# A change to a kernel

A Trainium2 kernel in raw Bass. Each change is traced through the code before it is run; then its result is given, and at the end why.

## The inputs

The reference program's inputs, by name, type and shape:

~~~text
x: float32 [32, 32, 128]
ctx_1024: float32 [32, 257, 128]
mask_1x1xSxS2_ik1: int32 [1, 1, 32, 257]
L0_xattn_Wq: float32 [128, 128]
L0_xattn_Wk: float32 [128, 128]
L0_xattn_Wv: float32 [128, 128]
L0_xattn_Wo: float32 [128, 128]
L0_xattn_bo: float32 [128]
L0_attn_q1_w: float32 [128, 128]
L0_attn_q1_b: float32 [128]
L0_attn_k1_w: float32 [128, 128]
L0_attn_k1_b: float32 [128]
L0_attn_k2_w: float32 [128, 128]
L0_attn_k2_b: float32 [128]
L0_attn_gw_w: float32 [8, 1]
L0_attn_gw_b: float32 [1]
L0_attn_sw_w: float32 [8, 1]
L0_attn_sw_b: float32 [1]
L0_attn_cp_w: float32 [128, 128]
L0_attn_cp_b: float32 [128]
L0_ffn_router_w: float32 [16, 128]
L0_ffn_bias: float32 [16]
L0_ffn_gate_w: float32 [16, 128, 128]
L0_ffn_up_w: float32 [16, 128, 128]
L0_ffn_down_w: float32 [16, 128, 128]
L0_ffn_sh_gate_w: float32 [128, 256]
L0_ffn_sh_up_w: float32 [128, 256]
L0_ffn_sh_down_w: float32 [256, 128]
L1_xattn_wq: float32 [128, 128]
L1_xattn_bq: float32 [128]
L1_xattn_wk: float32 [128, 128]
L1_xattn_bk: float32 [128]
L1_xattn_wv: float32 [128, 128]
L1_xattn_bv: float32 [128]
L1_xattn_wo: float32 [128, 128]
L1_xattn_bo: float32 [128]
L1_xattn_wnq: float32 [8, 8]
L1_xattn_bnq: float32 [8]
L1_xattn_wnk: float32 [8, 8]
L1_xattn_bnk: float32 [8]
L1_xattn_temperature: float32 [16, 1, 1]
L1_xattn_gamma: float32 [128]
L1_attn_w_qkv: float32 [384, 128]
L1_attn_w_proj: float32 [128, 128]
L1_attn_b_proj: float32 [128]
L1_attn_w_dwc: float32 [128, 3]
L1_attn_b_dwc: float32 [128]
L1_ffn_Wq: float32 [128, 128]
L1_ffn_routers: float32 [255, 128]
L1_ffn_leaf_keys: float32 [256, 128]
L1_ffn_leaf_values: float32 [256, 128]
L1_ffn_Wout_w: float32 [128, 128]
L1_ffn_Wout_b: float32 [128]
L2_attn_Wq: float32 [128, 128]
L2_attn_Wk: float32 [128, 128]
L2_attn_Wv: float32 [128, 128]
L2_attn_Wo: float32 [128, 128]
L2_attn_lambda_q1: float32 [8]
L2_attn_lambda_k1: float32 [8]
L2_attn_lambda_q2: float32 [8]
L2_attn_lambda_k2: float32 [8]
L2_ffn_Wg: float32 [128, 16]
L2_ffn_w1: float32 [16, 128, 512]
L2_ffn_w2: float32 [16, 512, 128]
L3_xattn_Wq: float32 [128, 128]
L3_xattn_b_q: float32 [128]
L3_xattn_Wk: float32 [128, 128]
L3_xattn_b_k: float32 [128]
L3_xattn_Wv: float32 [128, 128]
L3_xattn_b_v: float32 [128]
L3_xattn_Wo: float32 [128, 128]
L3_xattn_b_o: float32 [128]
L3_attn_Wk: float32 [128, 128]
L3_attn_Wq: float32 [128, 128]
L3_attn_Wv: float32 [128, 128]
L3_attn_Wo: float32 [128, 128]
L3_attn_bo: float32 [128]
L3_attn_kln_w: float32 [8]
L3_attn_kln_b: float32 [8]
L3_attn_qln_w: float32 [8]
L3_attn_qln_b: float32 [8]
L3_ffn_gate_w: float32 [128, 8]
L3_ffn_gate_b: float32 [8]
L3_ffn_w1: float32 [8, 128, 512]
L3_ffn_b1: float32 [8, 512]
L3_ffn_w2: float32 [8, 512, 128]
L3_ffn_b2: float32 [8, 128]
L3_ffn_ws1: float32 [128, 512]
L3_ffn_bs1: float32 [512]
L3_ffn_ws2: float32 [512, 128]
L3_ffn_bs2: float32 [128]
~~~

## The kernel

This version passes the check below. Parts that the changes do not touch are left out, as marked.

~~~python
from contextlib import ExitStack
import numpy as np
import concourse.bass as bass
from concourse import mybir
F32 = mybir.dt.float32
BF16 = mybir.dt.bfloat16
I32 = mybir.dt.int32
ALU = mybir.AluOpType
ACT = mybir.ActivationFunctionType
AX = mybir.AxisListType
P = 128
B, Q = 32, 32
T = B * Q
KEYS = 257
NT = T // P
HB = 512
HALVES = (0, 1)
# ... lines 18 to 57 left out
def constant_blocks():
# ... lines 59 to 67 left out
    blocks = {
# ... lines 69 to 86 left out
        "key_back": np.broadcast_to(np.arange(KEYS)[None, :] - 512.0, (P, KEYS)),
        "slot_iota": np.broadcast_to(np.arange(T)[None, :], (P, T)),
        "slot_of": p + P * np.arange(NT)[None, :],
        "until": p <= c,
        "before16": np.broadcast_to((np.arange(16)[None, :] < np.arange(16)[:, None]).reshape(1, 256), (P, 256)),
        "rest16": np.broadcast_to(15.0 - np.arange(16)[None, :], (P, 16)),
# ... lines 93 to 97 left out
        "expert_back": np.broadcast_to(np.arange(16)[None, :] - 64.0, (P, 16)),
    }
    return {k: np.ascontiguousarray(v, dtype=np.float32) for k, v in blocks.items()}
def part_selectors(n):
    r = np.arange(3 * n)[None, :, None] % n == np.arange(n)[:, None, None]
    return np.ascontiguousarray(np.broadcast_to(r, (n, 3 * n, P))).astype(mybir.dt.np(BF16))
# ... lines 104 to 110 left out
FAMILIES = {
# ... lines 112 to 124 left out
    "block_y": [(n + "_y", 4) for n in ("l0x", "l2a", "l3a")],
    "block_s_read": [(n + "_s_read", 4) for n in ("l0x", "l2a", "l3a")],
# ... lines 127 to 133 stand in the diff
    "operands_prepared": [("l0a_gb", 1), ("l2a_ls", 1)],
    "queries_ready": [("l0a_qp", 2), ("l1a_qf", 2), ("l2a_qrope", 2), ("l3a_qn", 2)],
# ... lines 136 to 138 left out
    "units_weighted": [("l0f_mix", 32), ("l3f_mix", 64)],
# ... lines 140 to 150 left out
    "summed": [("l1x_var", 2), ("l2a_var", 2)],
    "turned": [("l0a_tr", 4), ("l1f_t", 4), ("l2f_xt", 1)],
# ... lines 153 to 161 stand in the diff
    "counts_ready": [("l1a_num", 2), ("l2f_pre", 1)],
    "gates_multiplied": [("l1f_g", 4), ("l2f_row", 2)],
# ... lines 164 to 167 left out
    "second_masked": [("l0b_masked", 8), ("l2x_hit", 8)],
    "second_kept": [("l0b_pt", 4), ("l2x_sim", 8)],
# ... lines 170 to 179 stand in the diff
        ("ls", 2), ("el", 2), ("tl", 2), ("att", 5))},
}
# ... lines 182 to 187 left out
def build(nc, io):
    ctx = ExitStack()
    with ctx:
        def sb(name, shape, dt=F32):
            return ctx.enter_context(nc.sbuf_tensor(name, shape, dt))
        sems = {}
        def sem(name):
            name = FAMILY.get(name, (name, 0))[0]
            if name not in sems:
                sems[name] = ctx.enter_context(nc.semaphore(name))
            return sems[name]
        def since(name, n):
            return n + FAMILY.get(name, (name, 0))[1]
        ps = ctx.enter_context(nc.psum_tensor("ps", [P, 8, HB], F32))
# ... lines 202 to 204 left out
        X = sb("X", [P, T])
        XN = sb("XN", [P, T])
        SCRATCH = sb("SCRATCH", [P, 6, T])
        A0, A1, A2, A3, A4, A5 = (SCRATCH[:, i, :] for i in range(6))
        TOK = sb("TOK", [P, NT, P])
        CT32 = sb("CT32", [P, B, Q])
# ... lines 211 to 221 left out
        DIFF = sb("DIFF", [P, 2, 16, Q])
        ST = sb("ST", [P, 4, 64])
        def cst(name):
            a, n = CONST_COLS[name]
            return CST[:, a:a + n]
# ... lines 227 to 230 left out
        def half(x, h):
            return x[:, h * HB:(h + 1) * HB]
        def tile4(x, t):
            return x[:, t * P:(t + 1) * P].rearrange("p (b q) -> p b q", b=4)
        def over(x, axis, n):
            y = x.unsqueeze(axis)
            shape = list(y.shape)
            shape[axis] = n
            return y.broadcast_to(shape)
# ... lines 240 to 250 left out
        PX = sb("PX", [P, 2, 4, KEYS])
        CONVW = sb("CONVW", [P, 3])
        ROUT = sb("ROUT", [P, 255])
        WG2 = sb("WG2", [P, 16])
# ... lines 255 to 261 stand in the diff
            return m
        def inverse_tensor(pe, name, n, sq, mat, banks, between=None):
# ... lines 264 to 275 left out
            for h in HALVES:
                pe.wait_ge(sem(name + "_inv"), since(name + "_inv", 2 * n + h + 1))
                for t in range(4):
                    root = ROOT[:, h, t:t + 1].broadcast_to([P, P]) if k == 1 else half(sq, h)[:, t * P:(t + 1) * P]
                    m = pe.transpose(ps[:, banks[1] + h, t * P:(t + 1) * P], root, cst("ident"))
                m.then_inc(sem(name + "_spread"), 1)
        def inverse_scalar(act, name, n, mat, bank, eps):
            for h in HALVES:
                act.wait_ge(sem(name + "_var"), since(name + "_var", 2 * n + h + 1))
                w4 = 4 * P // GROUPS[mat]
                act.activation(ROOT[:, h, 0:w4], ps[:, bank + h, 0:w4], ACT.Sqrt, bias=eps).then_inc(sem(name + "_sd"), 1)
# ... lines 287 to 302 left out
        def norm_scalar(act, name, n, xc, sq, mat, eps, bank=0, between=None):
# ... lines 304 to 310 left out
            inverse_scalar(act, name, n, mat, bank + 2, eps)
            if between:
                between(1)
        def norm_vector(dve, name, n, src, xc, sq, mat, out, out_ready, bank=0, between=None):
            for h in HALVES:
                dve.wait_ge(sem(name + "_mean"), since(name + "_mean", 2 * n + h + 1))
                dve.tensor_tensor(half(xc, h), half(src, h), ps[:, bank + h, :], ALU.subtract).then_inc(sem(name + "_xc"), 1)
# ... lines 318 to 322 left out
            for h in HALVES:
                dve.wait_ge(sem(name + "_spread"), since(name + "_spread", 2 * n + h + 1))
                dve.tensor_tensor(half(out, h), half(xc, h), ps[:, bank + h, :], ALU.mult).then_inc(sem(out_ready), 1)
# ... lines 326 to 331 left out
        def project(pe, weight, src, banks, done, waits=()):
            for h in HALVES:
                for name, count in waits:
                    pe.wait_ge(sem(name), since(name, count + h))
                pe.matmul(ps[:, banks[h], :], weight, half(src, h), start=True, stop=True).then_inc(sem(done), 1)
# ... lines 337 to 395 left out
        def block_softmax_vector(dve, name, out):
            for u in range(PAIRS + 2):
                if u < PAIRS:
# ... lines 399 to 408 left out
                    dve.tensor_tensor(sm3, s3, over(mx3, 3, Q), ALU.subtract).then_inc(sem(name + "_s_read"), 1)
                if 1 <= u <= PAIRS:
# ... lines 411 to 413 left out
                    total, inv = ST[:, 1, 0:32], ST[:, 2, 0:32]
# ... lines 415 to 457 left out
        def heads_products(pe, masked, other, u, after=None):
# ... lines 459 to 462 left out
            for b in range(8):
                n = 8 * u + b
                for g in range(4):
                    m = pe.matmul(ps[:, g, b * Q:(b + 1) * Q], masked[32 * g:32 * g + 32, n, :],
                                  other[32 * g:32 * g + 32, n * Q:(n + 1) * Q], start=(after is None), stop=True,
                                  skip_group_check=True)
# ... lines 469 to 505 left out
        def heads_vector(dve, name, out):
            for u in range(PAIRS + 2):
                if u < PAIRS:
# ... lines 509 to 514 left out
                    dve.tensor_tensor(sm, s4, over(mx, 3, Q), ALU.subtract).then_inc(sem(name + "_s_read"), 1)
# ... lines 516 to 554 left out
        def l0x_scalar(act):
# ... lines 556 to 559 left out
            for h in HALVES:
                act.wait_ge(sem("l0x_k"), since("l0x_k", h + 1))
                act.copy(half(A3, h), ps[:, 6 + h, :]).then_inc(sem("l0x_kc"), 1)
# ... lines 563 to 568 left out
        def l0x_vector(dve):
# ... lines 570 to 573 left out
            dve.wait_ge(sem("ld_small"), since("ld_small", 16 * SMALL_LOADS))
# ... lines 575 to 600 left out
        RT = sb("RT", [P, 12, P])
        def half_tok(x, h):
            return x[:, 4 * h:4 * h + 4, :].rearrange("p t c -> p (t c)")
        def l0a_tensor(pe):
            def vtile(u):
                if u >= 2:
                    pe.wait_ge(sem("l0a_vs"), since("l0a_vs", u - 1))
                heads_values_tensor(pe, 4 + u % 2, XN, cst("ident"), u).then_inc(sem("l0a_hv"), 1)
# ... lines 609 to 627 left out
            pe.matmul(ps[:, 6, P:2 * P], cst("until_row"), RT[:, 0, :], start=True, stop=True).then_inc(sem("l0a_c"), 1)
# ... lines 629 to 639 left out
            for u in range(PAIRS + 2):
# ... lines 641 to 658 left out
                if 1 <= u <= PAIRS:
# ... lines 660 to 663 left out
                    heads_values_tensor(pe, 6 + n % 2, A1, cst("ident"), n).then_inc(sem("l0b_hv"), 1)
# ... lines 665 to 676 left out
        def l0a_scalar(act):
# ... lines 678 to 683 left out
            act.activation(RT[:, 0, :], ps[:, 6, 0:P], ACT.Sigmoid, bias=vec("L0_attn_gw_b")).then_inc(sem("l0a_gs"), 1)
# ... lines 685 to 688 left out
            act.activation(RT[:, 1, :], ps[:, 7, 0:P], ACT.Sigmoid, bias=vec("L0_attn_sw_b")).then_inc(sem("l0a_rs"), 1)
            act.wait_ge(sem("l0a_gmax"), since("l0a_gmax", 1))
            act.activation(RT[:, 0, :], RT[:, 0, :], ACT.Ln).then_inc(sem("l0a_ln"), 1)
            vtile(0)
            act.wait_ge(sem("l0a_cum"), since("l0a_cum", 1))
            act.activation(RT[:, 2, :], RT[:, 2, :], ACT.Exp).then_inc(sem("l0a_gc"), 1)
# ... lines 695 to 701 left out
        def l0a_vector(dve):
# ... lines 703 to 711 left out
            dve.tensor_scalar(RT[:, 0, :], RT[:, 0, :], 1e-6, None, ALU.max).then_inc(sem("l0a_gmax"), 1)
# ... lines 713 to 720 left out
            dve.tensor_scalar(RT[:, 2, :], ps[:, 6, P:2 * P], -30.0, 30.0, ALU.max, ALU.min).then_inc(sem("l0a_cum"), 1)
# ... lines 722 to 730 left out
            for h in HALVES:
                c = slice(64 * h, 64 * h + 64)
                dve.tensor_tensor(wide(half(A2, h)), over(RT[:, 4, c], 2, HD), over(RT[:, 1, c], 2, HD),
                                  ALU.mult).then_inc(sem("l0a_wide"), 1)
                dve.tensor_copy(wide(half_tok(TOK, h)), over(RT[:, 3, c], 2, HD)).then_inc(sem("l0a_wide"), 1)
# ... lines 736 to 755 left out
            for u in range(PAIRS + 2):
                if u < PAIRS:
                    keep(PTH[:, u % 2], "l0a", u)
                if 1 <= u <= PAIRS:
# ... lines 760 to 764 left out
                    dve.tensor_tensor(batches(A1[:, c])[:, :, 0:Q - 1], batches(XN[:, c])[:, :, 1:Q],
                                      batches(A2[:, c])[:, :, 0:Q - 1], ALU.subtract).then_inc(sem("l0a_et"), 1)
# ... lines 767 to 780 left out
            spread(pool, "l0b", A5, "l0a_k2s", 0, MASKEDB)
            spread(pool, "l0a", A3, "l0a_kp")
# ... lines 783 to 794 stand in the diff
            before = cst("before16").rearrange("p (j i) -> p j i", i=16)[:, 0:n, 0:n]
            dve.tensor_tensor(m, over(values, 2, n), over(values, 3, n), ALU.is_ge)
# ... lines 797 to 799 left out
            rows, cols = RT[:, 10, 0:NT * n].rearrange("p (t j) -> p t j", t=NT), RT[:, 11, 0:NT * n].rearrange("p (t j) -> p t j", t=NT)
            dve.tensor_reduce(rows, m, AX.X, ALU.add)
            dve.tensor_reduce(cols, m.rearrange("p t j i -> p t i j"), AX.X, ALU.add)
            dve.drain()
            dve.tensor_tensor(rows, rows, cols, ALU.subtract)
# ... lines 805 to 822 stand in the diff
        def route_tensor(pe, weight, n, bank=0, tiles=range(NT)):
# ... lines 824 to 840 stand in the diff
            def gate(e, h):
# ... lines 842 to 849 left out
            def gate_up(e):
                if e in (2, 10):
                    pe.wait_ge(sem("l0f_w%d" % (1 + e // 10)), since("l0f_w%d" % (1 + e // 10), 16))
# ... lines 853 to 864 stand in the diff
                        pe.wait_ge(sem("l0f_unit"), since("l0f_unit", 2 * e + h + 1))
                    else:
                        pe.wait_ge(sem("l0f_mix"), since("l0f_mix", 2 * e - 3 + h))
                    pe.matmul(ps[:, 6 + h, :], EW[:, e, 2, :], half(UNIT[:, e % UNITS], h), start=(e == 0), stop=(e == E0 - 1),
                              skip_group_check=True).then_inc(sem("l0f_down"), 1)
# ... lines 870 to 876 left out
            for e in range(2, LEAD + 1):
# ... lines 878 to 893 stand in the diff
            act.wait_ge(sem("l0f_logits"), since("l0f_logits", 2))
# ... lines 895 to 901 stand in the diff
                        act.wait_ge(sem("l0f_unit"), since("l0f_unit", 2 * e - 3 + h))
                    act.activation(half(SILU[:, e % 2], h), ps[:, h, :], ACT.Silu).then_inc(sem("l0f_silu"), 1)
                for h in HALVES:
                    act.wait_ge(sem("l0f_up"), since("l0f_up", 2 * e + h + 1))
                    act.copy(half(UP[:, e % 2], h), ps[:, 2 + h, :]).then_inc(sem("l0f_upc"), 1)
        def l0f_vector(dve):
            ln_vector(dve, 2)
            dve.tensor_copy(IDB[:], cst("ident"))
            dve.wait_ge(sem("l0f_scores"), since("l0f_scores", 1))
            scores, s = tiles(0), tiles(1)
            dve.tensor_tensor(s, scores, over(ROW[:, 0:16], 1, NT), ALU.add)
            dve.drain()
            four = RT[:, 1, :].rearrange("p (g a b) -> p g a b", a=2, b=2)
            hi, lo = (RT[:, k, 0:64].rearrange("p (g a) -> p g a", a=2) for k in (2, 3))
# ... lines 916 to 918 left out
            top, low, second = RT[:, 4, 0:32], RT[:, 5, 0:32], RT[:, 6, 0:32]
# ... lines 920 to 928 left out
            grank = tiles(7, 4)
            rank(dve, tiles(4, 4), grank, 4, big[:, 0:P])
            dve.tensor_scalar(grank, grank, 2.0, None, ALU.is_lt)
            dve.drain()
            s4 = RT[:, 1, :].rearrange("p (g e) -> p g e", e=4)
            masked = RT[:, 8, :].rearrange("p (g e) -> p g e", e=4)
            gate4 = over(RT[:, 7, 0:32], 2, 4)
            dve.tensor_tensor(masked, s4, gate4, ALU.mult)
            dve.drain()
            dve.tensor_scalar(RT[:, 7, 0:32], RT[:, 7, 0:32], 1.0, None, ALU.subtract)
# ... lines 939 to 941 left out
            chosen = tiles(9)
            rank(dve, tiles(8), chosen, 16, big)
            dve.tensor_scalar(chosen, chosen, 4.0, None, ALU.is_lt)
            dve.drain()
            dve.tensor_tensor(chosen, chosen, scores, ALU.mult)
            dve.drain()
            total = RT[:, 2, 0:NT]
            dve.tensor_reduce(total, chosen, AX.X, ALU.add)
            dve.drain()
            dve.tensor_scalar(total, total, 1e-20, None, ALU.add)
            dve.drain()
            dve.reciprocal(total, total)
# ... lines 954 to 964 stand in the diff
            for r in range(2):
                rows = slice(64 * r, 64 * r + 32)
                dve.tensor_copy(QUADS[rows], over(MBIAS[rows, 0:2 * P].rearrange("p (c k) -> p c k", c=2), 2, 4))
                dve.tensor_copy(MAXR[rows].rearrange("p k (h q) -> p k h q", h=8), over(over(cst("q_of")[rows], 1, 8), 1, 2))
            dve.tensor_tensor(ROWS[:], over(cst("eight_row"), 2, P), over(cst("head_row"), 1, 8), ALU.mult)
            for e in range(2, E0):
# ... lines 971 to 978 stand in the diff
        def l0f_gpsimd(pool):
            for e in range(E0):
# ... lines 981 to 987 left out
        def l0f_sync(sp):
            def experts(k, a, b):
                sp.dma_start(EW[:, a:b].rearrange("p e a n -> p e (a n)"),
                             io["l0f_w"][a:b].rearrange("e p c -> p e c")).then_inc(sem("l0f_w%d" % k), 16)
# ... lines 992 to 1000 stand in the diff
        VALL = part_of_turns(0, "p (b c) -> p b c", b=B, c=2 * P)
# ... lines 1002 to 1004 left out
        OUTS = PX[:].rearrange("p r g k -> p (r g k)")[:, 0:2 * HB].rearrange("p (r c) -> p r c", r=2)
        SUMS = PX[:].rearrange("p r g k -> p (r g k)")[:, 2 * HB:3 * HB].rearrange("p (r c) -> p r c", r=2)
        QUADS = sb("QUADS", [P, 2, 4, P], BF16)
        ROWS = sb("ROWS", [P, 8, P], BF16)
        MAXP = sb("MAXP", [P, 2, P], BF16)
        MAXR = sb("MAXR", [P, 2, 2 * P], BF16)
        NEGP = sb("NEGP", [P, 3, P], BF16)
        LEFTQ = sb("LEFTQ", [P, 16])
# ... lines 1013 to 1015 left out
        def ctx_loads(sp, n):
            for d in range(B // 2):
                if d >= RING:
                    sp.wait_ge(sem(n + "_kv"), since(n + "_kv", 2 * (d - RING) + 2))
                r = d % RING
                if n == "l3x" and d < RING:
                    sp.wait_ge(sem("l2f_y"), since("l2f_y", DUOS - RING + 1 + d))
                sp.dma_start(CB[:, 2 * r:2 * r + 2, :], io["ctx"][:, 2 * d:2 * d + 2, :]).then_inc(sem(n + "_c%d" % r), 16)
        def kv_tensor(pe, n, wk, wv, b):
            r, p = b % 8, b % 2
            if p == 0:
                pe.wait_ge(sem(n + "_c%d" % (r // 2)), since(n + "_c%d" % (r // 2), 16 * (b // 8) + 16))
# ... lines 1028 to 1069 left out
        def parts_gpsimd(pool, n, k):
# ... lines 1071 to 1074 left out
            left = LEFTQ[:].rearrange("p (b r s) -> p b r s", b=4, r=2)
            rows = MAXP[:, k % 2, :].rearrange("p (r z) -> p r z", r=2)[:, :, 32:56]
# ... lines 1077 to 1085 left out
            pool.tensor_copy(parts[:, 2], left).then_inc(sem(n + "_pt"), 1)
            pool.drain()
        def turn_tensor(pe, n, k):
            pe.wait_ge(sem(n + "_pt"), since(n + "_pt", k + 1))
            pe.wait_ge(sem(n + "_mx"), since(n + "_mx", min(4 * k + 5, B)))
            pe.matmul(ps[:, 0, 3 * P:4 * P], MAXP[:, k % 2, :], IDB[:], start=True, stop=True).then_inc(sem(n + "_tu"), 1)
        def turn_vector(dve, n, k):
            dve.wait_ge(sem(n + "_tu"), since(n + "_tu", k + 1))
            for r in range(2):
                rows = slice(64 * r + 32, 64 * r + 64)
# ... lines 1096 to 1098 left out
        def turned_tensor(pe, n, masked, b):
# ... lines 1100 to 1108 left out
            if masked:
                for c in range(2):
                    for r in range(2):
                        rows = slice(64 * r, 64 * r + 64)
                        m = pe.matmul(ps[:, 4 + r, c * 2 * P:(c + 1) * 2 * P], QUADS[rows, c, b % 4, :], MAXR[rows, b // 4 % 2, :],
                                      start=False, stop=True, skip_group_check=True)
            else:
                for r in range(2):
                    rows = slice(64 * r + 32, 64 * r + 64)
# ... lines 1118 to 1125 left out
        def values_tensor(pe, n, b):
            m, s = b // 2, b % 2 * P
            bank = 6 + m % 2
# ... lines 1129 to 1163 left out
        def product_gpsimd(pool, n):
            pool.wait_ge(sem(n + "_kev"), since(n + "_kev", B))
            pool.tensor_tensor(A0.rearrange("p (b q) -> p b q", q=Q), A1.rearrange("p (b q) -> p b q", q=Q),
                               KALL[:, :, KEYS - 1:KEYS].broadcast_to([P, B, Q]), ALU.mult).then_inc(sem(n + "_pr"), 1)
# ... lines 1168 to 1278 left out
                    last_tensor(pe, "l1x", w("L1_xattn_wv"), w("L1_xattn_wo"), "L1_xattn_bv")
                for b in range(*SEGMENTS[segment]):
                    kv_tensor(pe, "l1x", WNK[:], w("L1_xattn_wv"), b)
            ln_tensor(pe, 3, kv)
            project(pe, WNQ[:], XN, (2, 3), "l1x_qa", [("xn_ready", 7)])
            ctx_tensor(pe, "l1x", WNK[:], w("L1_xattn_wv"), True)
# ... lines 1285 to 1287 left out
            inverse_tensor(pe, "l1x", 0, A1, "mean", (2, 4))
# ... lines 1289 to 1336 left out
        CUBE = part_of_shared(2048, "p (x t c) -> p x t c", x=2, t=NT, c=P)
# ... lines 1338 to 1342 left out
        def l1a_tensor(pe):
# ... lines 1344 to 1389 left out
            for h in HALVES:
# ... lines 1391 to 1395 left out
                pe.matmul(out[:, :, 0:Q - 1], WCONV[:, 2, :], y[:, :, 1:Q], start=False, stop=True,
                          skip_group_check=True).then_inc(sem("l1a_out"), 1)
        def l1a_scalar(act):
# ... lines 1399 to 1402 left out
            for h in HALVES:
                squares(0, h, 2 * h + 1)
                act.wait_ge(sem("l1a_r"), since("l1a_r", 2 * h + 2))
                act.copy(VTOK[:, 4 * h:4 * h + 4, :], ps[:, 4 - 4 * h:8 - 4 * h, 2 * P:3 * P]).then_inc(sem("l1a_vc"), 1)
# ... lines 1407 to 1414 left out
            for h in HALVES:
                act.wait_ge(sem("l1a_qs"), since("l1a_qs", h + 1))
                act.copy(half(A0, h), ps[:, 2 + h, :]).then_inc(sem("l1a_q2"), 1)
                act.wait_ge(sem("l1a_num"), since("l1a_num", h + 1))
                act.copy(half(A2, h), ps[:, 4 + h, :]).then_inc(sem("l1a_y"), 1)
        def l1a_vector(dve):
# ... lines 1421 to 1436 left out
            for h in HALVES:
                cube, total = half_tok(CUBE[:, 0], h), RT[:, 0, 64 * h:64 * h + 64]
# ... lines 1439 to 1445 left out
                dve.tensor_tensor(heads(half_tok(POS[:, 0], h)), heads(cube), over(total, 2, HD), ALU.mult).then_inc(sem("l1a_kf"), 1)
# ... lines 1447 to 1451 left out
            for h in HALVES:
                cube, mixed = half_tok(CUBE[:, 1], h), half_tok(POS[:, 1], h)
                own, total = (RT[:, 1 + k, 64 * h:64 * h + 64] for k in range(2))
# ... lines 1455 to 1471 left out
                dve.tensor_tensor(heads(cube), heads(cube), over(total, 2, HD), ALU.mult).then_inc(sem("l1a_qf"), 1)
# ... lines 1473 to 1500 left out
        def roots_scalar(act, t, bank):
            act.wait_ge(sem("l2x_np"), since("l2x_np", t + 1))
            act.activation(RNB[:, t, :], ps[:, bank, 0:KEYS], ACT.Sqrt).then_inc(sem("l2x_nr"), 1)
# ... lines 1504 to 1532 left out
        def l1f_scalar(act):
# ... lines 1534 to 1551 left out
            for h in HALVES:
                act.wait_ge(sem("l1f_r"), since("l1f_r", h + 1))
                act.copy(half(A1, h), ps[:, h, :]).then_inc(sem("l1f_rc"), 1)
# ... lines 1555 to 1573 left out
        def l2x_sync(sp):
            sp.wait_ge(sem("x_ready"), since("x_ready", 10))
            for t in range(NT):
                if t >= 4:
                    sp.wait_ge(sem("l2x_pv"), since("l2x_pv", t - 3))
                sp.dma_start(CX[:, t % 4], io["ctx"][:, 4 * t:4 * t + 4, :]).then_inc(sem("l2x_c%d" % (t % 4)), 16)
                sp.dma_start(CTOK[:, t % 4], io["ctx_tok"][:, 4 * t:4 * t + 4]).then_inc(sem("l2x_c%d" % (t % 4)), 16)
                if t == 3:
                    for b in range(4):
                        sp.dma_start(LASTB[32 * b:32 * b + 32].rearrange("p t n -> p (t n)"),
                                     io["ctx_last"][b:b + 1, :].broadcast_to([32, T])).then_inc(sem("l2x_last"), 16)
        def l2x_tensor(pe):
            ln_tensor(pe, 6)
            pe.wait_ge(sem("xn_ready"), since("xn_ready", 14))
            for t in range(NT + 2):
# ... lines 1589 to 1615 left out
                if t >= 2:
# ... lines 1617 to 1620 left out
                    pe.transpose(ps[:, 7, 0:P], FOUND[:, p, :], cst("ident")).then_inc(sem("l2x_tr"), 1)
        def l2x_scalar(act):
# ... lines 1623 to 1625 left out
            for t in range(NT + 1):
                if t >= 1:
# ... lines 1628 to 1631 left out
                    act.copy(HITT[:, p].rearrange("p c n -> p (c n)"), ps[:, 4 + p, 0:2 * P]).then_inc(sem("l2x_hc"), 1)
# ... lines 1633 to 1700 left out
        def l2a_scalar(act):
# ... lines 1702 to 1704 left out
            for h in HALVES:
                act.wait_ge(sem("l2a_q"), since("l2a_q", h + 1))
                act.copy(half(A0, h), ps[:, 4 + h, :]).then_inc(sem("l2a_qc"), 1)
            for h in HALVES:
                act.wait_ge(sem("l2a_k"), since("l2a_k", h + 1))
                act.copy(half(A1, h), ps[:, 6 + h, :]).then_inc(sem("l2a_kc"), 1)
            for h in HALVES:
                act.wait_ge(sem("l2a_v"), since("l2a_v", h + 1))
                act.copy(half_tok(TOK, h), ps[:, h, :]).then_inc(sem("l2a_vc"), 1)
# ... lines 1714 to 1719 left out
        def l2a_vector(dve):
# ... lines 1721 to 1730 left out
            def rotate(x, bank, k, out, done, scale):
                for h in HALVES:
                    dve.wait_ge(sem(done[0]), since(done[0], h + 1))
# ... lines 1734 to 1743 left out
                    dve.drain().then_inc(sem(done[1]), 1)
# ... lines 1745 to 1851 left out
        def l2f_scalar(act):
            ln_scalar(act, 8)
            act.wait_ge(sem("l2f_lg"), since("l2f_lg", 1))
            act.activation(RT[:, 1, :], RT[:, 0, :], ACT.Exp).then_inc(sem("l2f_e"), 1)
            act.wait_ge(sem("l2f_xt"), since("l2f_xt", 1))
            act.copy(XPARTS[:, 0], ps[:, 4:6, :].rearrange("p h (t c) -> p (h t) c", t=4)).then_inc(sem("l2f_xp"), 1)
            for r in range(1, 3):
                act.wait_ge(sem("l2f_xl"), since("l2f_xl", r))
                act.copy(XPARTS[:, r], as_tiles((A5, A3)[r - 1])).then_inc(sem("l2f_xp"), 1)
# ... lines 1861 to 1865 left out
            for h in HALVES:
                act.wait_ge(sem("l2f_ds"), since("l2f_ds", h + 1))
                act.copy(half(A0, h), ps[:, 6 + h, :]).then_inc(sem("l2f_dc"), 1)
# ... lines 1869 to 1875 left out
        def l2f_vector(dve):
# ... lines 1877 to 1880 left out
            mx, total, idx, loc, far, base = (RT[:, 4, 16 * k:16 * k + NT] for k in range(6))
# ... lines 1882 to 1888 left out
            dve.tensor_tensor(logit, lg, over(mx, 2, 16), ALU.subtract).then_inc(sem("l2f_lg"), 1)
# ... lines 1890 to 1897 left out
            dve.tensor_tensor(as_tiles(A5), ps[:, 4:6, :].rearrange("p h (t c) -> p (h t) c", t=4), XPARTS[:, 0],
                              ALU.subtract).then_inc(sem("l2f_xl"), 1)
# ... lines 1900 to 1913 left out
            for t in range(NT):
                dve.tensor_scalar(DISPATCH[:, t, :], cst("slot_iota"), slot[:, t:t + 1], None,
                                  ALU.is_equal).then_inc(sem("l2f_disp"), 1)
                if t == 3:
                    dve.wait_ge(sem("l2f_xp"), since("l2f_xp", 2))
                    dve.tensor_tensor(as_tiles(A3), as_tiles(A5), XPARTS[:, 1], ALU.subtract).then_inc(sem("l2f_xl"), 1)
# ... lines 1920 to 1922 left out
            for j in range(DUOS):
                left, y = A4[:, 0:P], ps[:, 4 + j % 2, 0:P]
# ... lines 1925 to 1941 left out
        def l2f_sync(sp):
            def load(j, at, name):
                q = j % 4
                sp.dma_start(W8[:, 2 * q:2 * q + 2, at:at + 512],
                             io["l2f_w"][2 * j:2 * j + 2, :, at:at + 512].rearrange("e p c -> p e c")).then_inc(sem("l2f_%s%d" % (name, q)), 16)
# ... lines 1947 to 2006 left out
        def l3a_scalar(act):
# ... lines 2008 to 2011 left out
            for h in HALVES:
                act.wait_ge(sem("l3a_q"), since("l3a_q", h + 1))
                act.copy(half(A3, h), ps[:, 4 + h, :]).then_inc(sem("l3a_qc"), 1)
            for h in HALVES:
                act.wait_ge(sem("l3a_k"), since("l3a_k", h + 1))
                act.copy(half(A4, h), ps[:, 6 + h, :]).then_inc(sem("l3a_kc"), 1)
# ... lines 2018 to 2037 left out
        E3 = 9
# ... lines 2039 to 2052 stand in the diff
                if n >= 2:
                    pe.wait_ge(sem("l3f_gelu"), since("l3f_gelu", 2 * n - 3 + h))
                pe.matmul(ps[:, 2 * (n % 2) + h, :], w3(n // 4)[:, n % 4 * P:(n % 4 + 1) * P], half(XN, h),
                          start=True, stop=True).then_inc(sem("l3f_h"), 1)
            def hidden_both(n):
                if n == 4:
                    pe.wait_ge(sem("l3f_w1"), since("l3f_w1", 16))
                if n == N3 - 4:
# ... lines 2061 to 2072 stand in the diff
                        pe.wait_ge(sem("l3f_gelu"), since("l3f_gelu", 2 * n + h + 1))
                    else:
                        pe.wait_ge(sem("l3f_mix"), since("l3f_mix", 2 * n - 7 + h))
                    pe.matmul(ps[:, 6 + h, :], w3(n // 4)[:, 512 + n % 4 * P:512 + (n % 4 + 1) * P], half(UNIT3[:, n % 8], h),
                              start=(n == 0), stop=(n == N3 - 1), skip_group_check=True).then_inc(sem("l3f_down"), 1)
# ... lines 2078 to 2081 left out
                hidden(0, h)
            hidden_both(1)
# ... lines 2084 to 2113 stand in the diff
                        act.wait_ge(sem("l3f_down"), since("l3f_down", 2 * (n - 8) + h + 1))
                    act.activation(half(UNIT3[:, n % 8], h), ps[:, 2 * (n % 2) + h, :], ACT.Gelu,
# ... lines 2116 to 2131 stand in the diff
            dve.tensor_tensor(logit, ps[:, 4, 0:64].rearrange("p (t e) -> p t e", t=NT), over(ROW[:, 16:24], 1, NT), ALU.add)
            dve.drain()
            dve.tensor_reduce(mx, logit, AX.X, ALU.max)
            dve.drain()
            dve.tensor_tensor(less, logit, over(mx, 2, 8), ALU.subtract).then_inc(sem("l3f_lg"), 1)
            chosen = tiles(9, 8)
            rank(dve, logit, chosen, 8, SCRATCH[:, 0, 0:512])
            dve.tensor_scalar(chosen, chosen, 2.0, None, ALU.is_lt)
            dve.drain()
            dve.wait_ge(sem("l3f_e"), since("l3f_e", 1))
            dve.tensor_tensor(chosen, chosen, ex, ALU.mult)
            dve.drain()
            dve.tensor_reduce(total, chosen, AX.X, ALU.add)
            dve.drain()
# ... lines 2146 to 2161 stand in the diff
        def l3f_sync(sp):
            sp.wait_ge(sem("x_ready"), since("x_ready", 22))
# ... lines 2164 to 2172 stand in the diff
                 (l1a_tensor, l1a_scalar, l1a_vector, nothing, None),
                 (l1f_tensor, l1f_scalar, l1f_vector, nothing, None),
# ... lines 2175 to 2182 left out
        def _(sp):
            first = 4
            sp.dma_start(WTS[:, 0:first, :], io["weights"][:, 0:first, :]).then_inc(sem("ld_w0"), 16)
            sp.dma_start(CT32[:], io["ctx32"]).then_inc(sem("ld_ctx32"), 16)
            sp.dma_start(CST[:, 0:EARLY], io["constants"][:, 0:EARLY]).then_inc(sem("ld_cst"), 16)
            sp.dma_start(VEC[:], io["vectors"]).then_inc(sem("ld_cst"), 16)
            sp.dma_start(X[:], io["x"]).then_inc(sem("ld_x"), 16)
            sp.dma_start(CST[:, EARLY:], io["constants"][:, EARLY:]).then_inc(sem("ld_small"), 16)
            sp.dma_start(LASTT[:], io["ctx_last_t"]).then_inc(sem("ld_small"), 16)
            sp.dma_start(WTS[:, first:, :], io["weights"][:, first:, :]).then_inc(sem("ld_w1"), 16)
            sp.dma_start(RW0[:], io["rw0"]).then_inc(sem("ld_small"), 16)
# ... lines 2194 to 2201 stand in the diff
            sp.dma_start(WNQ[:], io["wnq"]).then_inc(sem("ld_small"), 16)
            sp.dma_start(WNK[:], io["wnk"]).then_inc(sem("ld_small"), 16)
            for g in range(4):
                sp.dma_start(MASKI[32 * g:32 * g + 32, :], io["mask"]).then_inc(sem("ld_small"), 16)
# ... lines 2206 to 2209 left out
            sp.dma_start(io["out"], X[:]).then_inc(sem("stored"), 16)
# ... lines 2211 to 2232 left out
def kernel(**inputs):
# ... lines 2234 to 2237 left out
    arrays["x"] = f["x"].reshape(T, P).T
    ctx = f["ctx_1024"]
    arrays["ctx32"] = ctx[:, :Q].transpose(2, 0, 1)
    square = [f[n].T if flip else f[n] for n, flip in WEIGHTS]
    qkv = f["L1_attn_w_qkv"]
    square += [qkv[i * P:(i + 1) * P].T for i in range(3)]
# ... lines 2244 to 2282 left out
    feeds, io = {}, {}
    for name, x in arrays.items():
        x = np.ascontiguousarray(x)
        feeds["in_" + name] = x
        io[name] = nc.dram_tensor("in_" + name, x.shape, mybir.dt.from_np(x.dtype), kind="ExternalInput").ap()
    io["last_rows"] = nc.dram_tensor("last_rows", (B, P), F32).ap()
    io["out"] = nc.dram_tensor("out_x", (P, T), F32, kind="ExternalOutput").ap()
# ... lines 2290 to 2292 left out
~~~

## The check

Each version is built for the chip and then run in the instruction-level simulator with its race detector on. The run must end, and the outputs must be finite and agree with the reference within bounds. A version can fail by a data race, a semaphore race, a deadlock, NaN or inf, wrong values, a read of memory that it has not written, or a refusal by the build. The simulator fills memory that was never written with NaN and refuses most reads of bytes that still belong to an earlier tile. The race detector takes semaphore waits and drains, with what follows from them, as order. Queue order serves between TensorE's matmuls and transposes, except in the row-tile case below; on another engine it does not order a compute instruction's write after an earlier compute instruction's read, whatever the distance. It also counts as data races, when nothing orders them, two engines on one PSUM bank and 32-partition quadrant, reads included; two matmuls from different row tiles of one tiling mode into one bank and quadrant; and two Pool instructions in which different Q7 cores both read or both write the same 16 partitions, the cores being counted from each operand's start partition. A wait on an engine's compute instruction covers its earlier compute instructions. Most reads of SBUF or PSUM bytes last written under another tensor's name are refused, padding included.

## Change 1, to the kernel above

~~~diff
--- before.py
+++ after.py
@@ -127,7 +127,7 @@
     "block_exp": [(n + "_exp", 4) for n in ("l0x", "l2a", "l3a")],
     "heads_values": [("l0x_hv", 4), ("l0a_hv", 4), ("l3a_hv", 4)],
     "values_spread": [("l0x_vs", 4), ("l0a_vs", 4), ("l3a_vs", 4)],
-    "combine_parts": [("l0f_parts", 1), ("l3f_parts", 1)],
+    "combine_ready": [("l0f_comb", 1), ("l3f_comb", 1)],
     "combine_turned": [("l0f_turned", 2), ("l3f_turned", 2)],
     "combine_copied": [("l0f_combt", 2), ("l3f_combt", 2)],
     "router_logits": [("l0f_logits", 2), ("l2f_logits", 1), ("l3f_logits", 2)],
@@ -153,9 +153,8 @@
     "expert_units": [("l0f_gate", 36), ("l2f_h", 16), ("l3f_h", 72)],
     "expert_w0": [("l0f_w0", 16), ("l2f_w0", 32), ("l3f_w0", 16)],
     "expert_w1": [("l0f_w1", 16), ("l2f_w1", 32), ("l3f_w1", 16)],
-    "selectors_loaded": [("l0f_sel", 16), ("l3f_sel", 16)],
+    "weight_rows": [("l0f_rows", 16), ("l3f_rows", 16)],
     "experts_added": [("l0f_down", 36), ("l3f_down", 72)],
-    "weights_spread": [("l0f_weight", 32), ("l3f_weight", 16)],
     "products_copied": [("l1a_q2", 2), ("l2f_rowc", 2)],
     "group_multiplied": [("l1a_w", 2), ("l2f_y", 8)],
     "group_taken": [("l1a_m", 2)],
@@ -170,10 +169,10 @@
     "second_outputs": [("l0b_o", 4), ("l2x_pv", 8)],
     "second_taken": [("l0b_o_read", 4), ("l2x_x", 8)],
     "second_values": [("l0b_vs", 4), ("l2x_hc", 8)],
-    "ctx_c0": [("l1x_c0", 64), ("l2x_c0", 64), ("l2f_v0", 32), ("l3x_c0", 64)],
-    "ctx_c1": [("l1x_c1", 64), ("l2x_c1", 64), ("l2f_v1", 32), ("l3x_c1", 64)],
-    "ctx_c2": [("l1x_c2", 64), ("l2x_c2", 64), ("l2f_v2", 32), ("l3x_c2", 64)],
-    "ctx_c3": [("l1x_c3", 64), ("l2x_c3", 64), ("l2f_v3", 32), ("l3x_c3", 64)],
+    "ctx_c0": [("l0f_c0", 64), ("l1x_c0", 64), ("l2x_c0", 64), ("l2f_v0", 32), ("l3x_c0", 64), ("l3f_c0", 32)],
+    "ctx_c1": [("l0f_c1", 64), ("l1x_c1", 64), ("l2x_c1", 64), ("l2f_v1", 32), ("l3x_c1", 64), ("l3f_c1", 32)],
+    "ctx_c2": [("l0f_c2", 64), ("l1x_c2", 64), ("l2x_c2", 64), ("l2f_v2", 32), ("l3x_c2", 64), ("l3f_c2", 32)],
+    "ctx_c3": [("l0f_c3", 64), ("l1x_c3", 64), ("l2x_c3", 64), ("l2f_v3", 32), ("l3x_c3", 64), ("l3f_c3", 32)],
     **{"ctx_" + s: [("l1x_" + s, n), ("l3x_" + s, n)] for s, n in (
         ("k", B), ("kev", B), ("kv", B), ("vev", B), ("vl", 1), ("vlc", 1), ("q0", 2), ("qb", 8), ("a", B), ("mx", B),
         ("pt", 8), ("tu", 8), ("ng", 8), ("st", B), ("ex", B), ("od", B), ("fx", 16), ("yo", 16), ("pr", 1), ("nt", 1),
@@ -255,7 +254,7 @@
         WG3 = sb("WG3", [P, 8])
         RW0 = sb("RW0", [P, 16])
         ROW = sb("ROW", [P, 32])
-        SMALL_LOADS = 18
+        SMALL_LOADS = 16
         def by_columns(pe, out, lhs, rhs):
             for c in range(0, P, 32):
                 m = pe.matmul(out[c:c + 32], lhs[:, c:c + 32], rhs, start=True, stop=True)
@@ -783,12 +782,13 @@
         NEG_LAMBDA = sb("NEG_LAMBDA", [P, 1])
         E0 = 18
         EW = part_of_turns(0, "p (e a n) -> p e a n", e=E0, a=3, n=P)
-        SEL = PX[:].rearrange("p r g k -> p (r g k)").bitcast(BF16)[0:54, 0:E0 * P].rearrange("p (e c) -> p e c", e=E0)
+        COMBR = PX[:].rearrange("p r g k -> p (r g k)")[:, 0:T]
+        ROWS_OUT = nc.dram_tensor("combine_rows", (16, T), F32).ap()
+        SPREAD = (PX[:].rearrange("p r g k -> p (r g k)")[:, T:2 * T], TOK[:].rearrange("p t c -> p (t c)"),
+                  CT32[:].rearrange("p b q -> p (b q)"), DIFF[:].rearrange("p r h q -> p (r h q)"))
         UNITS = 8
         UNIT = part_of_shared(0, "p (u t) -> p u t", u=UNITS, t=T)
         SILU, UP = (SCRATCH[:, i:i + 2, :] for i in (2, 4))
-        PARTS = sb("PARTS", [P, NT, 54], BF16)
-        COMBT = sb("COMBT", [P, T], BF16)
         IDB = sb("IDB", [P, P], BF16)
         def rank(dve, values, out, n, big):
             m = big.rearrange("p (t j i) -> p t j i", t=NT, i=n)
@@ -805,18 +805,6 @@
             dve.drain()
             dve.tensor_tensor(out, rows, over(cst("rest16")[:, 16 - n:16], 1, NT), ALU.add)
             dve.drain()
-        def split_parts(dve, comb, n, done):
-            left = RT[:, 10, 0:NT * n] if n <= 16 else RT[:, 10:12, :].rearrange("p a b -> p (a b)")[:, 0:NT * n]
-            left = left.rearrange("p (t e) -> p t e", t=NT)
-            dve.tensor_copy(PARTS[:, :, 0:n], comb)
-            dve.drain()
-            dve.tensor_tensor(left, comb, PARTS[:, :, 0:n], ALU.subtract)
-            dve.drain()
-            dve.tensor_copy(PARTS[:, :, n:2 * n], left)
-            dve.drain()
-            dve.tensor_tensor(left, left, PARTS[:, :, n:2 * n], ALU.subtract)
-            dve.drain()
-            dve.tensor_copy(PARTS[:, :, 2 * n:3 * n], left).then_inc(sem(done), 1)
         def tiles(i, n=16, count=1):
             x = RT[:, i:i + count, :].rearrange("p a b -> p (a b)")
             return x[:, 0:NT * n].rearrange("p (t e) -> p t e", t=NT)
@@ -824,17 +812,25 @@
             for t in tiles:
                 m = by_columns(pe, ps[:, bank, t * n:(t + 1) * n], XN[:, t * P:(t + 1) * P], weight)
             return m
-        def turn_parts_tensor(pe, rows, name, bank=0):
-            pe.wait_ge(sem(name + "_parts"), since(name + "_parts", 1))
+        def turn_weights_tensor(pe, comb, n, name, bank=0):
+            pe.wait_ge(sem(name + "_comb"), since(name + "_comb", 1))
             for t in range(NT):
-                m = pe.matmul(ps[0:rows, bank + t // 4, (t % 4) * P:(t % 4 + 1) * P], PARTS[:, t, 0:rows], IDB[:], start=True, stop=True)
+                m = pe.matmul(ps[0:n, bank + t // 4, (t % 4) * P:(t % 4 + 1) * P], comb[:, t, :], cst("ident"), start=True, stop=True)
                 if t % 4 == 3:
                     m.then_inc(sem(name + "_turned"), 1)
-        def turn_parts_scalar(act, rows, name, bank=0):
+        def turn_weights_scalar(act, n, name, bank=0):
             for h in HALVES:
                 act.wait_ge(sem(name + "_turned"), since(name + "_turned", h + 1))
-                act.copy(half(COMBT, h)[0:rows], ps[0:rows, bank + h, :]).then_inc(sem(name + "_combt"), 1)
-        LEAD = 6
+                act.copy(half(COMBR, h)[0:n], ps[0:n, bank + h, :]).then_inc(sem(name + "_combt"), 1)
+        def spread_weights(sp, name, first, n, per):
+            sp.wait_ge(sem(name + "_combt"), since(name + "_combt", 2))
+            sp.dma_start(ROWS_OUT[0:n], COMBR[first:first + n, :]).then_inc(sem(name + "_rows"), 16)
+            sp.wait_ge(sem(name + "_rows"), since(name + "_rows", 16))
+            for k in range(n):
+                if k >= 4:
+                    sp.wait_ge(sem(name + "_mix"), since(name + "_mix", per * (k - 3)))
+                sp.dma_start(SPREAD[k % 4], ROWS_OUT[k:k + 1, :].broadcast_to([P, T])).then_inc(sem(name + "_c%d" % (k % 4)), 16)
+        LEAD = 7
         def l0f_tensor(pe):
             ln_tensor(pe, 2)
             pe.wait_ge(sem("ld_small"), since("ld_small", 16 * SMALL_LOADS))
@@ -853,12 +849,6 @@
                 for h in HALVES:
                     gate(e, h)
                 up(e)
-            def select(e):
-                for h in HALVES:
-                    if e >= 3:
-                        pe.wait_ge(sem("l0f_mix"), since("l0f_mix", 2 * e - 5 + h))
-                    pe.matmul(ps[:, 4 + h, :], SEL[:, e, :], half(COMBT, h)[0:54], start=True,
-                              stop=True).then_inc(sem("l0f_weight"), 1)
             def down(e):
                 for h in HALVES:
                     if e < 2:
@@ -878,16 +868,11 @@
                 if e < 4:
                     down(e - 2)
                 gate_up(e)
-            pe.wait_ge(sem("l0f_sel"), since("l0f_sel", 16))
-            turn_parts_tensor(pe, 54, "l0f", 4)
+            turn_weights_tensor(pe, tiles(3, E0, 2)[:, :, 2:E0], 16, "l0f", 4)
             gate_up(LEAD + 1)
-            pe.wait_ge(sem("l0f_combt"), since("l0f_combt", 2))
-            select(2)
             for e in range(2, E0):
                 if e + LEAD < E0:
                     gate_up(e + LEAD)
-                if e + 1 < E0:
-                    select(e + 1)
                 down(e)
         def l0f_scalar(act):
             ln_scalar(act, 2)
@@ -895,7 +880,7 @@
             act.activation(RT[:, 0, :], ps[:, 4, 0:P], ACT.Sigmoid).then_inc(sem("l0f_scores"), 1)
             for e in range(E0):
                 if e == LEAD + 1:
-                    turn_parts_scalar(act, 54, "l0f", 4)
+                    turn_weights_scalar(act, 16, "l0f", 4)
                 for h in HALVES:
                     act.wait_ge(sem("l0f_gate"), since("l0f_gate", 2 * e + h + 1))
                     if e >= 2:
@@ -954,11 +939,8 @@
             dve.drain()
             dve.tensor_tensor(chosen, chosen, over(total, 2, 16), ALU.mult)
             comb = tiles(3, E0, 2)
-            dve.memset(comb[:, :, 0:2], 1.0)
-            dve.drain()
-            dve.tensor_scalar(comb[:, :, 2:E0], chosen, 2.5, None, ALU.mult)
-            dve.drain()
-            split_parts(dve, comb, E0, "l0f_parts")
+            dve.drain()
+            dve.tensor_scalar(comb[:, :, 2:E0], chosen, 2.5, None, ALU.mult).then_inc(sem("l0f_comb"), 1)
             dve.tensor_scalar(MBIAS[:], MASKI[:], 0.0, MASKED_OUT, ALU.is_equal, ALU.mult)
             dve.tensor_copy(QUADS[:], over(over(cst("quad_row"), 2, P), 1, 2))
             dve.drain()
@@ -971,8 +953,10 @@
                 for h in HALVES:
                     unit = half(UNIT[:, e % UNITS], h)
                     dve.wait_ge(sem("l0f_unit"), since("l0f_unit", 2 * e + h + 1))
-                    dve.wait_ge(sem("l0f_weight"), since("l0f_weight", 2 * e - 3 + h))
-                    dve.tensor_tensor(unit, unit, ps[:, 4 + h, :], ALU.mult).then_inc(sem("l0f_mix"), 1)
+                    if h == 0:
+                        c = "l0f_c%d" % ((e - 2) % 4)
+                        dve.wait_ge(sem(c), since(c, 16 * ((e - 2) // 4) + 16))
+                    dve.tensor_tensor(unit, unit, half(SPREAD[(e - 2) % 4], h), ALU.mult).then_inc(sem("l0f_mix"), 1)
             for h in HALVES:
                 dve.wait_ge(sem("l0f_down"), since("l0f_down", 2 * E0 - 1 + h))
                 dve.tensor_tensor(half(X, h), ps[:, 6 + h, :], half(X, h), ALU.add).then_inc(sem("x_ready"), 1)
@@ -992,9 +976,9 @@
             sp.wait_ge(sem("x_ready"), since("x_ready", 4))
             experts(0, 0, 2)
             experts(1, 2, 10)
-            sp.dma_start(SEL, io["l0f_sel"].rearrange("e p c -> p e c")).then_inc(sem("l0f_sel"), 16)
             sp.wait_ge(sem("l0b_o"), since("l0b_o", PAIRS))
             experts(2, 10, E0)
+            spread_weights(sp, "l0f", 0, 16, 2)
         RING = 4
         LAG = 6
         CB = PTXB[:].rearrange("p (b k) -> p b k", b=8)
@@ -2039,14 +2023,12 @@
         W3 = part_of_turns(0, "p (e c) -> p e c", e=E3 - 1, c=1024)
         W3L = SHARED[:, 8192:9216]
         BIAS3 = sb("BIAS3", [P, E3, 4])
-        SEL3 = PX[:].rearrange("p r g k -> p (r g k)").bitcast(BF16)[0:3 * E3, 0:E3 * P].rearrange("p (e c) -> p e c", e=E3)
         UNIT3 = part_of_shared(0, "p (u t) -> p u t", u=8, t=T)
-        AHEAD = 7
+        AHEAD = 8
         N3 = 4 * E3
         def w3(e):
             return W3[:, e, :] if e < E3 - 1 else W3L
-        B2 = sb("B2", [3 * E3, P])
-        B2P = sb("B2P", [3 * E3, 3, P], BF16)
+        B2 = sb("B2", [E3, P])
         def l3f_tensor(pe):
             ln_tensor(pe, 11)
             def hidden(n, h):
@@ -2061,12 +2043,6 @@
                     pe.wait_ge(sem("l3f_wl"), since("l3f_wl", 16))
                 for h in HALVES:
                     hidden(n, h)
-            def select(e):
-                for h in HALVES:
-                    if e >= 2:
-                        pe.wait_ge(sem("l3f_mix"), since("l3f_mix", 8 * (e - 1) - 1 + h))
-                    pe.matmul(ps[:, 4 + h, :], SEL3[:, e, :], half(COMBT, h)[0:3 * E3], start=True,
-                              stop=True).then_inc(sem("l3f_weight"), 1)
             def down(n):
                 for h in HALVES:
                     if n < 4:
@@ -2084,30 +2060,25 @@
             for n in range(4):
                 down(n)
                 hidden_both(n + 2)
-            for n in range(6, AHEAD + 3):
+            for n in range(6, AHEAD):
                 hidden_both(n)
-            turn_parts_tensor(pe, 3 * E3, "l3f", 4)
-            hidden_both(AHEAD + 3)
-            pe.wait_ge(sem("l3f_sel"), since("l3f_sel", 16))
-            pe.wait_ge(sem("l3f_combt"), since("l3f_combt", 2))
-            select(1)
-            for h in HALVES:
-                for k in range(3):
-                    pe.matmul(ps[:, 6 + h, :], B2P[:, k, :], half(COMBT, h)[0:3 * E3], start=False, stop=False,
-                              skip_group_check=True)
+            turn_weights_tensor(pe, tiles(3, E3), E3, "l3f", 4)
+            for n in range(AHEAD, AHEAD + 4):
+                hidden_both(n)
+            for h in HALVES:
+                pe.wait_ge(sem("l3f_combt"), since("l3f_combt", h + 1))
+                pe.matmul(ps[:, 6 + h, :], B2[:], half(COMBR, h)[0:E3], start=False, stop=False, skip_group_check=True)
             for n in range(4, N3):
                 if n + AHEAD < N3:
                     hidden_both(n + AHEAD)
                 down(n)
-                if n % 4 == 3 and n < N3 - 1:
-                    select(n // 4 + 1)
         def l3f_scalar(act):
             ln_scalar(act, 11)
             act.wait_ge(sem("l3f_lg"), since("l3f_lg", 1))
             act.activation(tiles(2, 8), tiles(1, 8), ACT.Exp).then_inc(sem("l3f_e"), 1)
             for n in range(N3):
-                if n == AHEAD + 3:
-                    turn_parts_scalar(act, 3 * E3, "l3f", 4)
+                if n == AHEAD:
+                    turn_weights_scalar(act, E3, "l3f", 4)
                 for h in HALVES:
                     act.wait_ge(sem("l3f_h"), since("l3f_h", 2 * n + h + 1))
                     if n >= 8:
@@ -2116,16 +2087,6 @@
                                    bias=BIAS3[:, n // 4, n % 4:n % 4 + 1]).then_inc(sem("l3f_gelu"), 1)
         def l3f_vector(dve):
             ln_vector(dve, 11)
-            dve.tensor_copy(B2P[:, 0, :], B2[:])
-            dve.drain()
-            dve.tensor_tensor(B2[:], B2[:], B2P[:, 0, :], ALU.subtract)
-            dve.drain()
-            dve.tensor_copy(B2P[:, 1, :], B2[:])
-            dve.drain()
-            dve.tensor_tensor(B2[:], B2[:], B2P[:, 1, :], ALU.subtract)
-            dve.drain()
-            dve.tensor_copy(B2P[:, 2, :], B2[:])
-            dve.drain()
             logit, less, ex, comb = tiles(0, 8), tiles(1, 8), tiles(2, 8), tiles(3, E3)
             mx, total = RT[:, 5, 0:NT], RT[:, 5, 16:16 + NT]
             dve.wait_ge(sem("l3f_logits"), since("l3f_logits", 2))
@@ -2146,16 +2107,15 @@
             dve.reciprocal(total, total)
             dve.memset(comb[:, :, 0:1], 1.0)
             dve.drain()
-            dve.tensor_tensor(comb[:, :, 1:E3], chosen, over(total, 2, 8), ALU.mult)
-            dve.drain()
-            split_parts(dve, comb, E3, "l3f_parts")
+            dve.tensor_tensor(comb[:, :, 1:E3], chosen, over(total, 2, 8), ALU.mult).then_inc(sem("l3f_comb"), 1)
             for n in range(4, N3):
                 for h in HALVES:
                     unit = half(UNIT3[:, n % 8], h)
-                    if n % 4 == 0:
-                        dve.wait_ge(sem("l3f_weight"), since("l3f_weight", n // 2 - 1 + h))
+                    if n % 4 == 0 and h == 0:
+                        c = "l3f_c%d" % ((n // 4 - 1) % 4)
+                        dve.wait_ge(sem(c), since(c, 16 * ((n // 4 - 1) // 4) + 16))
                     dve.wait_ge(sem("l3f_gelu"), since("l3f_gelu", 2 * n + h + 1))
-                    dve.tensor_tensor(unit, unit, ps[:, 4 + h, :], ALU.mult).then_inc(sem("l3f_mix"), 1)
+                    dve.tensor_tensor(unit, unit, half(SPREAD[(n // 4 - 1) % 4], h), ALU.mult).then_inc(sem("l3f_mix"), 1)
             for h in HALVES:
                 dve.wait_ge(sem("l3f_down"), since("l3f_down", 2 * N3 - 1 + h))
                 dve.tensor_tensor(half(X, h), ps[:, 6 + h, :], half(X, h), ALU.add).then_inc(sem("x_ready"), 1)
@@ -2164,9 +2124,9 @@
             sp.dma_start(BIAS3[:], io["l3f_w"][:, :, 1024:1028].rearrange("e p c -> p e c")).then_inc(sem("l3f_w0"), 16)
             sp.dma_start(W3[:, 0, :], io["l3f_w"][0][:, 0:1024]).then_inc(sem("l3f_w0"), 16)
             sp.dma_start(W3[:, 1:, :], io["l3f_w"][1:E3 - 1, :, 0:1024].rearrange("e p c -> p e c")).then_inc(sem("l3f_w1"), 16)
-            sp.dma_start(SEL3, io["l3f_sel"].rearrange("e p c -> p e c")).then_inc(sem("l3f_sel"), 16)
             sp.wait_ge(sem("x_ready"), since("x_ready", 24))
             sp.dma_start(W3L, io["l3f_w"][E3 - 1][:, 0:1024]).then_inc(sem("l3f_wl"), 16)
+            spread_weights(sp, "l3f", 1, E3 - 1, 8)
         parts = [(l0x_tensor, l0x_scalar, l0x_vector, l0x_gpsimd, None), (l0a_tensor, l0a_scalar, l0a_vector, l0a_gpsimd, None),
                  (l0f_tensor, l0f_scalar, l0f_vector, l0f_gpsimd, l0f_sync),
                  (l1x_tensor, l1x_scalar, l1x_vector, l1x_gpsimd, l1x_sync),
@@ -2194,8 +2154,7 @@
             sp.dma_start(ROW[:], io["rows"]).then_inc(sem("ld_small"), 16)
             sp.dma_start(WG2[:], io["wg2"]).then_inc(sem("ld_small"), 16)
             sp.dma_start(WG3[:], io["wg3"]).then_inc(sem("ld_small"), 16)
-            for k in range(3):
-                sp.dma_start(B2[k * E3:(k + 1) * E3, :], io["b2"]).then_inc(sem("ld_small"), 16)
+            sp.dma_start(B2[:], io["b2"]).then_inc(sem("ld_small"), 16)
             sp.dma_start(CONVW[:], io["convw"]).then_inc(sem("ld_small"), 16)
             sp.dma_start(ROUT[:], io["rout"]).then_inc(sem("ld_small"), 16)
             sp.dma_start(LROW[:].rearrange("p a d -> p (a d)"), io["lrow"]).then_inc(sem("ld_small"), 16)
~~~

### Trace

1. The diff, in order.
 - FAMILIES: `combine_parts` becomes `combine_ready`; `selectors_loaded` becomes `weight_rows` (16 each); `weights_spread` goes. `ctx_c0..3` gain `l0f_c*` (64) in front of `l1x_c*` and `l3f_c*` (32) at the end.
 - `SMALL_LOADS` 18 to 16.
 - `SEL`, `PARTS`, `COMBT` go. `COMBR` = PX[0:1024]. `ROWS_OUT` is DRAM (16, 1024). `SPREAD` = PX[1024:2048], TOK, CT32, DIFF.
 - `split_parts` goes; `turn_weights_*` use fp32 comb and `cst("ident")` into banks 4 and 5; `spread_weights` goes on the SP queue; `LEAD` 6 to 7.
 - l0f: `select` goes; DVE multiplies by `SPREAD` in SBUF instead of banks 4 and 5; SP spreads 16 rows.
 - l3f: `SEL3`, `B2P` go; `B2` is [9, P]; `AHEAD` 7 to 8; turn at n = 8; SP spreads 8 rows.
 - Start loads: one B2 load in place of three.

2. Counts. B2 loads fall from 3 to 1, so 18 - 2 = 16 agrees with `SMALL_LOADS`. In l0f, 16 rows over 4 semaphores give 4 x 16 = 64 each; in l3f, 8 rows give 2 x 16 = 32. `l0f_mix` counts 16 experts x 2 = 32; `l3f_mix` counts 32 units x 2 = 64. The offsets agree with what is incremented.

3. Shapes. PX holds 2 x 4 x 257 = 2056 columns, so 2T = 2048 fits. TOK is 8 x 128, CT32 32 x 32, DIFF 2 x 16 x 32: 1024 each. The turn takes comb [128, 16] as stationary operand and ident [128, 128] moving, so the output is [16, 128] at partition 0, four per 2 KiB bank. ACT writes `COMBR` rows 0..15, and SP stores 16 rows from 0 in l0f, and rows 1..8 of 9 in l3f. B2 [9, 128] with `COMBR[0:9]` has equal K. All legal.

4. Does DVE order its comb write? `chosen` is multiplied, `dve.drain()` follows, then comb is written with `then_inc(sem("l0f_comb"), 1)`. `comb[:, :, 0:2]` is never written, but the turn reads only `[:, :, 2:E0]`. In l3f, column 0 is set by memset, drained, and the product carries the increment. PE reads RT[3:5] after that; the printed DVE lines up to its wait on `l0f_down` do not write RT, and the turns precede the downs on PE. Closed.

5. Removed waits on banks 4 and 5. `select` waited on mix, and PE waited on `l0f_combt`. Now the banks are written by the router, read by ACT (`l0f_scores`), then by the turn after `l0f_comb`, then read by ACT. A later PE writer is in l1x, after `down(17)`, which waits on `l0f_mix`; DVE's mix waited on `l0f_c*`, whose DMA followed SP's wait on `l0f_combt` 2. The chain holds. In l3f, DVE reads logits from bank 4 before it raises `l3f_comb`, and PE waits on `l3f_combt` itself.

6. Run-ahead in l0f with LEAD = 7. PE issues gate_up up to 7, the turn, gate_up(8), then e = 2: gate_up(9), down(2). Unit 9 takes slot 1, whose down(1) was already issued at e = 3 of the first loop. Middle: e = 8 issues gate_up(15) into slot 7, and down(7) is earlier. Last: e = 10 issues gate_up(17), slot 1, with down(9) earlier. ACT's turn at e = 8 stands before silu(8), as on PE. No cycle.

7. Run-ahead in l3f with AHEAD = 8. Hidden 8..11 follow the turn; hidden(11) needs gelu(9), which needs down(1), issued earlier. At n = 4, hidden(12) needs gelu(10), hence down(2). At n = 27, hidden(35) needs gelu(33), hence down(25), earlier. SP issues `l3f_wl` before the spread, so hidden(32) is not held by it. No cycle.

8. Do DMAs within one l0f ring share a semaphore while both in flight? k = 4 on `l0f_c0` waits for mix 2 x (4 - 3) = 2, meaning both halves of expert 2 multiplied, after a wait on c0 at 16. k = 12 waits for mix 18, after expert 10 (k = 8) is consumed. Each slot has one DMA in flight. In l3f, k = 4 waits for mix 8, all four units of k = 0. Closed within the layer.

9. What follows on the SP queue? The last trips: k = 12 waits mix 18, k = 13 mix 20, k = 14 mix 22, k = 15 mix 24. Mix 24 shows k = 0..11 consumed; k = 12..15 may all still be in flight when SP leaves `spread_weights`. Next in `parts` comes `l1x_sync`. Its own lines are left out, but the loads are in `ctx_loads`: for d = 0..3, `if d >= RING` skips the kv wait, and `if n == "l3x" and d < RING` is the only other wait, not taken for l1x. So `sp.dma_start(CB[:, 2 * r:2 * r + 2, :], ...)` raises `l1x_c0..c3` with no wait printed there.

10. Do these meet? `l1x_c0` and `l0f_c0` are one semaphore, `ctx_c0`. DVE for e = 14 waits `since(c, 16 * 3 + 16)` = 64. At that time c0 stands at 48, k = 12 owes 16 and l1x d = 0 owes another 16. Increments from d = 0 can fill the count to 64 while k = 12 still lacks some. The Trainium skill's DMA page says completion is not FIFO per issuing engine, and that two DMAs in flight on one semaphore let such a wait pass early. Nothing between the k = 15 issue and d = 0 in the printed code waits for mix 26. The same holds for c1..c3 with k = 13..15.

11. Could an unseen line of `l1x_sync` close it? The l1x loads formerly opened their family, so they needed no guard against an earlier user of the semaphore; the l3x case carries its guard within `ctx_loads`. A wait for the finished l0f in `l1x_sync` would close it, but is not visible. Before the change SP went straight from `experts(2, 10, E0)` to these loads, which fits a prefetch.

12. The l3f side. `l3f_c0` follows `l3x_c0`; SP waits `x_ready` 24 before the spread, and that follows the layer before. `ROWS_OUT` is rewritten only then, after l0f's reads were awaited. l2x loads wait `x_ready` 10. Closed.

13. Other users of TOK, CT32 and DIFF: earlier readers lie behind SP's wait on `l0f_combt`, which follows l0f's scores. Later readers of CT32, if any, are left out.

14. Weighing: counts, shapes, banks and run-ahead close. The one open place is step 10, where l1x's first context loads may raise `ctx_c0..3` while the last four l0f spreads are in flight. The forecast is a semaphore race on DVE's wait for `l0f_c0` at 64, subject to the unseen body of `l1x_sync`.

Verdict before the run: it fails with a semaphore race (chance of passing: 25 in 100).

### Result

The version failed with a semaphore race.

~~~text
SemaphoreRace: DVE (I-9170) waits for semaphore $113 ctx_c0 >= 64, which can be met by SP (I-103) (incremented it to 64) and also by SP (I-110) (incremented it to 80): on hardware the wait may pass after either.
~~~

## Trying a fix

Step 10 found this fault. `ctx_c0` is `l0f_c0` and `l1x_c0`; DVE (I-9170) waits for 64, which SP (I-103) meets, while SP (I-110) raises it to 80. SP must await the four final spread counts before the l1x loads, not the multiplications.

~~~diff
--- before.py
+++ after.py
@@ -980,4 +980,6 @@
             experts(2, 10, E0)
             spread_weights(sp, "l0f", 0, 16, 2)
+            for k in range(4):
+                sp.wait_ge(sem("l0f_c%d" % k), since("l0f_c%d" % k, 64))
         RING = 4
         LAG = 6
~~~

Every l1x increment of `ctx_c0` to `ctx_c3` now follows all four spreads on its semaphore, so it follows the increments that DVE's wait for 64 counted. The new waits need only DMAs already issued and add no cycle. `l3f_sync` is the last user of the family and starts behind `x_ready` 24. The risk left is a hidden fault, such as a left-out reader of `CT32` or `DIFF`, which the first message could have masked. Chance of passing: 78 in 100.

The patched version passed the check.

The pass confirms that the four count waits remove the reported race; the patched version was not run on a chip. The patch cures it and keeps the change, but orders more than the race needs: d = 0 waits for all four semaphores, where a wait by `r` in `ctx_loads` would wait for one. "not the multiplications" is too strict as a must, since a wait for those of experts 14 to 17 would also do. "starts behind `x_ready` 24" is false: `l3f_sync` starts with `since("x_ready", 22)`; 24 precedes `l3f_wl` and the spread.

## Why change 1 failed

An increment that a wait did not count is safe when it comes after that wait, or after the increments that the wait counted; the l1x loads came after neither. The message applies this rule, and the Trainium skill's DMA page supports it for two DMAs in flight on one semaphore. Before the change the l1x loads opened the family, so they met no earlier waiter. A chip could multiply by a `SPREAD` row not fully landed (not run).

The trace in hindsight. The forecast was right. Step 10 decided it, on the count of step 9. One clause of step 4, "the turns precede the downs on PE", is too wide: `down(0)` and `down(1)` in l0f, and `down(0)` to `down(3)` in l3f, are issued before the turn. The order still holds, since DVE waits for the last downs, which follow it.

Step 11 rested on the left-out body of `l1x_sync`. The result settles that doubt: no unseen line ordered the loads safely. Its remark that SP "went straight" to these loads before the change also leaned on those lines. Step 13 left later readers of `CT32` open; the patched version, which differs only in the added waits, passed, whatever those readers are. The message names only `ctx_c0`; the same race on `ctx_c1` to `ctx_c3` follows from the code and was not run separately.

To carry over. When a new stage joins a shared semaphore ahead of an existing user, check that the next user's first increments come after the new stage's last waits or after the increments those waits count; a ring's own guard leaves its last slots uncovered.
